# A change to a kernel

A Trainium2 kernel in Tile for eight cores. Each change is traced through the code before it is run; then its result is given, and at the end why.

## The inputs

From the reference program:

~~~python
kernel_name = 'mk_conv_preact_d2_conv_nhwc1024_r4_c8eeff'
~~~

The reference program's inputs, by name, type and shape, before any split over the cores:

~~~text
x: bfloat16 [32, 16, 16, 256]
L0_conv_Wq: bfloat16 [256, 256]
L0_conv_Wk: bfloat16 [256, 256]
L0_conv_Wv: bfloat16 [256, 256]
L0_conv_bv: bfloat16 [256]
L0_conv_Wo: bfloat16 [256, 256]
L0_conv_bo: bfloat16 [256]
L0_conv_logit_scale: bfloat16 [16, 1, 1]
L0_conv_cpb_w1: bfloat16 [128, 2]
L0_conv_cpb_b1: bfloat16 [128]
L0_conv_cpb_w2: bfloat16 [16, 128]
L1_conv_w_qkv0: bfloat16 [256, 768]
L1_conv_w_out0: bfloat16 [256, 256]
L1_conv_w_qkv1: bfloat16 [256, 768]
L1_conv_w_out1: bfloat16 [256, 256]
~~~

## The kernel

This version passes the check below.

~~~python
import math
from contextlib import ExitStack
import numpy as np
import ml_dtypes
from concourse.kernels.custom_comms.operand import get_peer_info
from concourse.libnrt import ArmIdentity
from concourse import mybir
import concourse.bass as bass
F32 = mybir.dt.float32
BF = mybir.dt.bfloat16
AF = mybir.ActivationFunctionType
ALU = mybir.AluOpType
NI = 4
SKEW = 3
P2P = (2, 3)
NODE = 128
PAS = {a.logical: a.pa for a in (ArmIdentity(i, n=NODE) for i in range(NODE))}
SAFE = 4.0
def input_shard_spec():
    return {"x": (("core_a", "core_b", "hbm"), None, None, None)}
def _consts():
    p = np.arange(128)
    cols = {}
    parts = []
    n = 0
    def add(name, a):
        nonlocal n
        full = np.zeros((128, a.shape[1]), np.float32)
        full[: a.shape[0]] = a
        cols[name] = (n, a.shape[1])
        n += a.shape[1]
        parts.append(full)
    q = np.arange(128)
    w, r, c = q // 64, (q // 8) % 8, q % 8
    src = r * 16 + (8 * w + c + 4) % 16
    P1 = np.zeros((128, 128))
    P1[src, q] = 1
    add("P1", P1)
    add("ident", np.eye(128))
    add("P2", P1.T)
    ss = np.zeros((128, 2, 32))
    for ch in range(2):
        for j in range(32):
            ss[:, ch, j] = (j % 16) == ch * 8 + p // 16
    add("ss", ss.reshape(128, 64))
    bd = ((p[:, None] % 32) // 16 == np.arange(32)[None, :] // 16) / 16.0
    add("bd", bd)
    vm = np.zeros((128, 2, 256))
    for s in range(2):
        vm[:, s, :] = (((p // 16) % 2) == s)[:, None]
    add("vm", vm.reshape(128, 512))
    m = np.zeros((16, 16), np.int32)
    cnt = 0
    for hs in ((0, -8), (-8, -4), (-4, None)):
        for ws in ((0, -8), (-8, -4), (-4, None)):
            m[hs[0] : hs[1], ws[0] : ws[1]] = cnt
            cnt += 1
    m = m.reshape(2, 8, 2, 8).transpose(0, 2, 1, 3).reshape(2, 2, 64)
    wm = np.zeros((2, 64, 2, 64))
    for t in range(2):
        for ww in range(2):
            wm[ww, :, t, :] = m[t, ww][:, None] == m[t, ww][None, :]
    add("wm", wm.reshape(128, 128))
    bi = np.zeros((64, 2, 2, 128))
    hc = p // 16
    for ch in range(2):
        for par in range(2):
            for j in range(32):
                bi[j, ch, par] = (hc + ch * 8 == j % 16) & (hc % 2 == par)
        for j in range(16):
            bi[32 + j, ch, 0] = hc + ch * 8 == j
    add("bi", bi.reshape(64, 512))
    add("one2", np.ones((2, 128)))
    qd = ((q // 8) % 8 // 4) * 2 + (q % 8) // 4
    ga = np.zeros((128, 128))
    for g in range(4):
        for ww in range(2):
            ga[32 * g + 8 * ww] = w == ww
            for k in range(4):
                ga[32 * g + 8 * ww + 1 + k] = (w == ww) & (qd == k)
    add("ga", ga)
    cb = np.concatenate(parts, 1).astype(ml_dtypes.bfloat16)
    grp = (p[:, None] // 8 == p[None, :] // 8).astype(np.float32)
    G = grp / 8.0
    v = np.arange(7, -8, -1, dtype=np.float32) / 7 * 8.0
    f = np.sign(v) * np.log2(np.abs(v) + 1.0) / 3.0
    f = np.broadcast_to(f, (128, 15))
    mk = np.zeros((128, 4))
    for k in range(2):
        mk[:, k] = (p // 16) % 2 == k
        mk[:, 2 + k] = (p // 32) % 2 == k
    cf = np.concatenate([G, mk], 1).astype(np.float32)
    f = np.array(f, np.float32)
    pen = np.zeros((128, 2, 4, 64))
    qd = qd[:64]
    for t in range(2):
        for ww in range(2):
            for k in range(4):
                ok = wm[ww, np.argmax(qd == k), t, :]
                for g in range(4):
                    pen[32 * g + 8 * ww + 1 + k, t] = (ok - 1) * 4096.0
    pen = pen.reshape(128, 512).astype(ml_dtypes.bfloat16)
    return cb, cols, cf, pen, f
def kernel(tc, ins, outs):
    nc = tc.nc
    out = outs[0]
    x = ins["x"]
    cb_np, cols, cf_np, pen_np, f_np = _consts()
    cb_d = nc.inline_tensor(cb_np, name="cb_tab")
    cf_d = nc.inline_tensor(cf_np, name="cf_tab")
    f_d = nc.inline_tensor(f_np, name="f_tab")
    pen_d = nc.inline_tensor(pen_np, name="pen_tab")
    with ExitStack() as es:
        const = es.enter_context(tc.sbuf_pool(name="const", bufs=1))
        big = es.enter_context(tc.sbuf_pool(name="big", bufs=1))
        wk = es.enter_context(tc.sbuf_pool(name="wk", bufs=1))
        sm = es.enter_context(tc.sbuf_pool(name="sm", bufs=8))
        ps = es.enter_context(tc.psum_pool(name="ps", bufs=4))
        pS = es.enter_context(tc.psum_pool(name="pS", bufs=1))
        x_sb = const.tile([128, NI, 2, 256], BF, name="x_sb")
        cb = const.tile([128, cb_np.shape[1]], BF, name="cb")
        cf = const.tile([128, cf_np.shape[1]], F32, name="cf")
        w4 = const.tile([128, 4, 2, 256], BF, name="w4")
        xf = x.rearrange("b h w c -> (h w) b c")
        def ld_x(eng, dst, b0, b1, part):
            if part == 0:
                eng.dma_start(out=dst[:, b0:b1, 0, :], in_=xf[64:192, b0:b1])
            elif part == 1:
                eng.dma_start(out=dst[0:64, b0:b1, 1, :], in_=xf[192:256, b0:b1])
            else:
                eng.dma_start(out=dst[64:128, b0:b1, 1, :], in_=xf[0:64, b0:b1])
        def ld_w(eng, dst, i):
            nm_ = ["Wq", "Wk", "Wv", "Wo"][i]
            eng.dma_start(out=dst[:, i, :, :], in_=ins["L0_conv_" + nm_].rearrange("(a p) i -> p a i", p=128))
        def ld_small(engs, small):
            ls, w1, b1, w2, f15 = small
            engs[0].dma_start(out=w1[:], in_=ins["L0_conv_cpb_w1"][:, :])
            engs[1].dma_start(out=b1[:], in_=ins["L0_conv_cpb_b1"].rearrange("(p o) -> p o", o=1))
            engs[0].dma_start(out=f15[:], in_=f_d[:, :])
            engs[2].dma_start(out=ls[0:16, :], in_=ins["L0_conv_logit_scale"].rearrange("h a b -> h (a b)"))
            engs[3].dma_start(out=w2[:], in_=ins["L0_conv_cpb_w2"][:, :])
        def small_tiles(pool, tag):
            return [
                pool.tile([p, n], dt, name=nm_, tag=nm_ if tag is None else f"{tag}{nm_}")
                for p, n, nm_, dt in (
                    (16, 1, "ls", BF),
                    (128, 2, "w1", BF),
                    (128, 1, "b1", BF),
                    (16, 128, "w2", BF),
                    (128, 15, "f15", F32),
                )
            ]
        tc.mark_branch_hint_location("row_maxima", "LikelyTaken", [mybir.EngineType.PE])
        small = small_tiles(const, None)
        lsr = const.tile([1, 16], BF, name="lsr")
        bv = const.tile([128, 2], BF, name="bv")
        bo = const.tile([1, 256], BF, name="bo")
        nc.sync.dma_start(out=lsr[:], in_=ins["L0_conv_logit_scale"].rearrange("h a b -> (a b) h"))
        nc.scalar.dma_start(out=cb[:, 0:256], in_=cb_d[:, 0:256])
        ld_x(nc.sync, x_sb, 0, 1, 0)
        ld_x(nc.scalar, x_sb, 0, 1, 1)
        ld_x(nc.sync, x_sb, 0, 1, 2)
        nc.scalar.preload_act_table_set("natural_log_exp_and_others")
        ld_small([nc.gpsimd, nc.gpsimd, nc.gpsimd, nc.gpsimd], small)
        nc.gpsimd.dma_start(out=cf[:], in_=cf_d[:, :])
        ld_w(nc.sync, w4, 0)
        ld_w(nc.scalar, w4, 1)
        for i in range(3):
            ld_x(nc.sync, x_sb, 1, 2, i)
        ld_w(nc.scalar, w4, 2)
        nc.sync.dma_start(out=cb[:, 256:], in_=cb_d[:, 256:])
        for i in range(3):
            ld_x(nc.sync, x_sb, 2, NI, i)
        ld_w(nc.sync, w4, 3)
        nc.gpsimd.dma_start(out=bv[:], in_=ins["L0_conv_bv"].rearrange("(c p) -> p c", p=128))
        nc.gpsimd.dma_start(out=bo[:], in_=ins["L0_conv_bo"].rearrange("(o c) -> o c", o=1))
        wqkv = const.tile([128, 2, 2, 768], BF, name="wqkv")
        wout = const.tile([128, 2, 2, 256], BF, name="wout")
        for i in range(2):
            nc.sync.dma_start(out=wqkv[:, i, :, :], in_=ins[f"L1_conv_w_qkv{i}"].rearrange("(k p) o -> p k o", p=128))
        for i in range(2):
            nc.sync.dma_start(out=wout[:, i, :, :], in_=ins[f"L1_conv_w_out{i}"].rearrange("(k p) o -> p k o", p=128))
        class K:
            pass
        def views(cb, cf, x, w4, small):
            def C(name):
                o, n = cols[name]
                return cb[:, o : o + n]
            K.ident, K.P1, K.P2, K.bd, K.one2, K.ga = C("ident"), C("P1"), C("P2"), C("bd"), C("one2"), C("ga")
            K.ssm = C("ss").rearrange("p (c j) -> p c j", c=2)
            K.vm = C("vm").rearrange("p (s c) -> p s c", s=2)
            K.wm = C("wm").rearrange("p (t n) -> p t n", t=2)
            K.bi = C("bi").rearrange("p (c a n) -> p c a n", c=2, a=2)
            K.G1, K.mq = cf[:, 0:128], cf[:, 130:132]
            K.x, K.w4 = x, w4
            K.ls, K.w1, K.b1, K.w2, K.f15 = small
        wz = const.tile([128, 512], BF, name="wz")
        nc.vector.memset(wz[:], 0.0)
        pw = ps.tile([128, 512], F32, name="pw", tag="mm")
        for i in range(5):
            nc.tensor.matmul(pw[:], wz[:, 0:128], wz[:], start=True, stop=True)
        epsb = const.tile([128, 1], F32, name="epsb")
        nc.vector.memset(epsb[:], 1e-5)
        c40 = const.tile([128, 1], F32, name="c40")
        nc.vector.memset(c40[:], 40.0)
        marks = {}
        m8 = const.tile([128, 1], F32, name="m8")
        nc.vector.memset(m8[:], -8.0)
        lsf = const.tile([64, 1], F32, name="lsf")
        nc.vector.memset(lsf[:], 8.0 * math.log(2.0))
        nm = const.tile([128, NI, 512], BF, name="nm")
        nc.vector.memset(nm[:], 0.0)
        lmax = const.tile([1, 1], F32, name="lmax")
        nc.vector.tensor_reduce(lmax[:], lsr[:], axis=mybir.AxisListType.X, op=ALU.max)
        flag = const.tile([1, 1], mybir.dt.int32, name="flag")
        nc.vector.tensor_scalar(flag[:], lmax[:], SAFE, None, op0=ALU.is_gt)
        wT = const.tile([128, 2, 4, 256], BF, name="wT")
        def weight_T(i):
            pt = ps.tile([128, 2, 256], BF, name="pt", tag="mm")
            for k in range(2):
                for a in range(2):
                    nc.tensor.transpose(pt[:, k, a * 128 : (a + 1) * 128], K.w4[:, i, a, k * 128 : (k + 1) * 128], K.ident)
            if i % 2:
                nc.scalar.copy(wT[:, :, i, :], pt[:])
            else:
                nc.vector.tensor_copy(wT[:, :, i, :], pt[:])
        E = const.tile([128, 4, 2, 4, 64], BF, name="E")
        th = const.tile([128, 16, 64], F32, name="th")
        def log_scale():
            nc.vector.tensor_scalar(
                lsf[0:16, :], K.ls[:], math.log(100.0), 8.0 * math.log(2.0), op0=ALU.min, op1=ALU.add
            )
        def setup_sigma(loop=False):
            w1f = const.tile([128, 3], F32, name="w1f", tag="w1f")
            nc.vector.tensor_copy(w1f[:, 0:2], K.w1[:])
            nc.vector.tensor_copy(w1f[:, 2:3], K.b1[:])
            pre = const.tile([128, 15, 15], F32, name="pre", tag="pre")
            pre2 = const.tile([128, 15, 15], F32, name="pre2", tag="pre2")
            nc.vector.tensor_scalar(
                pre[:], K.f15[:].unsqueeze(2).to_broadcast([128, 15, 15]), w1f[:, 0:1], w1f[:, 2:3], op0=ALU.mult, op1=ALU.add
            )
            nc.vector.scalar_tensor_tensor(
                pre2[:], K.f15[:].unsqueeze(1).to_broadcast([128, 15, 15]), w1f[:, 1:2], pre[:], op0=ALU.mult, op1=ALU.add
            )
            hT = const.tile([128, 8, 15, 8], BF, name="hT", tag="hT")
            for cn in range(8):
                if cn % 2:
                    nc.scalar.activation(hT[:, cn], pre2[:, :, 7 - cn : 15 - cn], AF.Relu)
                else:
                    nc.vector.tensor_scalar_max(hT[:, cn], pre2[:, :, 7 - cn : 15 - cn], 0.0)
            w2p = ps.tile([128, 16], BF, name="w2p", tag="mm")
            nc.tensor.transpose(w2p[:], K.w2[:], K.ident[0:16, 0:16])
            w2T = const.tile([128, 16], BF, name="w2T", tag="w2T")
            nc.vector.tensor_copy(w2T[:], w2p[:])
            yield
            thv = th[:].rearrange("p (g c a) n -> p c g a n", g=4, c=2)
            if loop:
                with tc.For_i(0, 8, 1) as rn:
                    hs = wk.tile([128, 8, 8, 8], BF, name="hs", tag="B1")
                    nc.vector.tensor_copy(hs[:], hT[:, :, bass.ds(7 - rn, 8), :])
                    pb = ps.tile([128, 8, 16], F32, name="pb", tag="mm")
                    for cn in range(8):
                        for w in range(2):
                            nc.tensor.matmul(
                                pb[w * 64 : w * 64 + 64, cn, :],
                                hs[:, cn].rearrange("p a b -> p (a b)"),
                                w2T[:],
                                start=True,
                                stop=True,
                            )
                    for c in range(2):
                        nc.vector.tensor_scalar(
                            thv[:, c, :, :, bass.ds(rn * 8, 8)],
                            pb[:].rearrange("p n (c g a) -> p c g a n", c=2, g=4)[:, c],
                            -40.0,
                            40.0,
                            op0=ALU.max,
                            op1=ALU.add,
                        )
            for half in range(0 if loop else 2):
                pb = ps.tile([128, 32, 16], F32, name="pb", tag="mm")
                for nn in range(32):
                    n = half * 32 + nn
                    rn, cn = n // 8, n % 8
                    lt = hT[:, cn, 7 - rn : 15 - rn, :].rearrange("p a b -> p (a b)")
                    for w in range(2):
                        marks["pb"] = nc.tensor.matmul(pb[w * 64 : w * 64 + 64, nn, :], lt, w2T[:], start=True, stop=True)
                for c in range(2):
                    nc.scalar.activation(
                        thv[:, c, :, :, half * 32 : half * 32 + 32],
                        pb[:].rearrange("p n (c g a) -> p c g a n", c=2, g=4)[:, c],
                        AF.Relu,
                        bias=c40[:],
                    )
            yield
            yield
            yield
            with ExitStack() as order:
                if not loop:
                    order.enter_context(tc.issue_after(marks["a"].ins))
                for hv in [slice(0, 16)] if loop else [slice(0, 8), slice(8, 16)]:
                    thf = th[:, hv].rearrange("p h n -> p (h n)")
                    nc.scalar.activation(thf, thf, AF.Exp, scale=-1.0, bias=c40[:])
                    nc.scalar.activation(thf, thf, AF.Ln, bias=1.0)
                    nc.scalar.activation(thf, thf, AF.Exp, scale=-1.0)
        def setup_E():
            yield from setup_sigma()
            e0 = const.tile([128, 4, 4, 64], BF, name="e0")
            for hv in (slice(0, 2), slice(2, 4)):
                nc.scalar.activation(
                    e0[:, hv].rearrange("p g c n -> p (g c n)"),
                    th[:, hv.start * 4 : hv.stop * 4].rearrange("p h n -> p (h n)"),
                    AF.Exp,
                    scale=16.0,
                    bias=m8[:],
                )
                for g in range(hv.start, hv.stop):
                    for t in range(2):
                        nc.gpsimd.tensor_tensor(
                            E[:, g, t], e0[:, g], K.wm[:, t].unsqueeze(1).to_broadcast([128, 4, 64]), op=ALU.mult
                        )
            yield
        xc = const.tile([128, NI, 2, 256], F32, name="xc")
        def setup_c():
            bvb = const.tile([128, 2, 128], BF, name="bvb")
            nc.gpsimd.tensor_copy(bvb[:], bv[:].unsqueeze(2).to_broadcast([128, 2, 128]))
            cp = ps.tile([128, 256], F32, name="cp", tag="mm")
            for k in range(2):
                nc.tensor.matmul(cp[:], bvb[:, k, :], wT[:, k, 3, :], start=(k == 0), stop=False)
            nc.tensor.matmul(cp[:], K.one2[0:1, :], bo[:], start=False, stop=True)
            cs = const.tile([128, 256], F32, name="cs")
            nc.scalar.copy(cs[:], cp[:])
            for i in range(NI):
                nc.gpsimd.tensor_add(xc[:, i], x_sb[:, i], cs[:].unsqueeze(1).to_broadcast([128, 2, 256]))
        vaug = [const.tile([128, 2, 16, 17], BF, name=f"vaug{i}") for i in range(NI)]
        every = big.tile([128, NI, 8, 512], BF, name="every")
        o_all = big.tile([128, NI, 2, 256], BF, name="o_all")
        def group_norm_T(src_tok, perm, b):
            pt = ps.tile([128, 2, 256], BF, name="pt2", tag="mm")
            for k in range(2):
                for t in range(2):
                    nc.tensor.transpose(
                        pt[:, k, t * 128 : (t + 1) * 128], src_tok[:, t, k * 128 : (k + 1) * 128], perm
                    )
            xT = wk.tile([128, 2, 256], BF, name="xT", tag=f"A{b}")
            nc.vector.tensor_copy(xT[:], pt[:])
            yield
            st = sm.tile([128, 2, 6], F32, name="st")
            ag = sm.tile([128, 2, 2], F32, name="ag")
            sv = sm.tile([128, 2, 1], F32, name="sv")
            for k in range(2):
                nc.vector.bn_stats(st[:, k], xT[:, k, :])
            for k in range(2):
                nc.vector.bn_aggr(ag[:, k], st[:, k])
            nc.vector.tensor_mul(sv[:], ag[:, :, 0:1], ag[:, :, 0:1])
            nc.vector.tensor_add(ag[:, :, 1:2], ag[:, :, 1:2], sv[:])
            gp = ps.tile([128, 2, 2], F32, name="gp", tag="mm")
            with ExitStack() as order:
                if "pb" in marks:
                    order.enter_context(tc.issue_after(marks.pop("pb").ins))
                nc.tensor.matmul(gp[:].rearrange("p a b -> p (a b)"), K.G1, ag[:].rearrange("p a b -> p (a b)"), start=True, stop=True)
            yield
            mm = sm.tile([128, 2], F32, name="mm_")
            m2 = sm.tile([128, 2], F32, name="m2")
            a = sm.tile([128, 2], F32, name="a")
            nc.scalar.copy(mm[:], gp[:, :, 0])
            nc.scalar.square(m2[:], gp[:, :, 0])
            nc.vector.tensor_sub(m2[:], gp[:, :, 1], m2[:])
            nc.scalar.activation(m2[:], m2[:], AF.Ln, bias=epsb[:])
            marks["a"] = nc.scalar.activation(a[:], m2[:], AF.Exp, scale=-0.5)
            xn = wk.tile([128, 2, 256], BF, name="xn", tag=f"B{b}")
            for k in range(2):
                nc.vector.tensor_scalar(
                    xn[:, k, :], xT[:, k, :], mm[:, k : k + 1], a[:, k : k + 1], op0=ALU.subtract, op1=ALU.mult
                )
            yield
            return xn
        def values(b, xn):
            va = vaug[b]
            pv = ps.tile([128, 2, 256], F32, name="pv", tag="mm")
            for t in range(2):
                for k in range(2):
                    nc.tensor.matmul(
                        pv[:, t, :], xn[:, k, t * 128 : (t + 1) * 128], wT[:, k, 2, :], start=(k == 0), stop=(k == 1)
                    )
            nc.scalar.copy(va[:, :, :, 0:16], pv[:].rearrange("p t (h e) -> p t h e", h=16))
        def front(b, with_v, xi):
            xn = yield from group_norm_T(xi, K.P1, b)
            qk = wk.tile([128, 2, 2, 256], BF, name="qk", tag=f"F{b}")
            for i in range(2):
                pq = ps.tile([128, 2, 256], F32, name="pq", tag="mm")
                for mch in range(2):
                    for k in range(2):
                        nc.tensor.matmul(
                            pq[:, mch, :], wT[:, k, i, mch * 128 : (mch + 1) * 128], xn[:, k, :], start=(k == 0), stop=(k == 1)
                        )
                nc.scalar.copy(qk[:, i], pq[:])
            sq = wk.tile([128, 2, 2, 256], BF, name="sq", tag=f"G{b}")
            for i in range(2):
                (nc.gpsimd if with_v and b else nc.vector).tensor_mul(sq[:, i], qk[:, i], qk[:, i])
            yield
            if with_v:
                values(b, xn)
                yield
            if b == 0 and with_v:
                log_scale()
            pss = ps.tile([64, 256], F32, name="pss", tag="mm")
            for i in range(2):
                for k in range(2):
                    nc.tensor.matmul(pss[i * 32 : i * 32 + 32, :], K.ssm[:, k, :], sq[:, i, k, :], start=(k == 0), stop=(k == 1))
            r = wk.tile([64, 256], BF, name="r", tag=f"R{b}")
            rl = wk.tile([64, 256], F32, name="rl", tag=f"D{b}")
            nc.vector.tensor_scalar_max(rl[:], pss[:], 1e-24)
            nc.scalar.activation(rl[:], rl[:], AF.Ln, scale=65536.0)
            nc.scalar.activation(r[:], rl[:], AF.Exp, scale=-0.5, bias=lsf[:])
            yield
            qh = wk.tile([128, 2, 2, 256], BF, name="qh", tag=f"G{b}")
            kh = wk.tile([128, 2, 256], BF, name="kh", tag=f"C{b}")
            prk = ps.tile([128, 2, 256], F32, name="prk", tag="mm")
            for c in range(2):
                nc.tensor.matmul(prk[:, c, :], K.bi[32:48, c, 0, :], r[32:48, :], start=True, stop=True, tile_position=(32, 0))
            nc.vector.tensor_mul(kh[:], qk[:, 1], prk[:])
            for c in range(2):
                prq = ps.tile([128, 2, 256], F32, name="prq", tag="mm")
                for a in range(2):
                    nc.tensor.matmul(prq[:, a, :], K.bi[0:16, c, a, :], r[0:16, :], start=True, stop=True, tile_position=(0, 0))
                nc.vector.tensor_mul(qh[:, c], qk[:, 0, c, :].unsqueeze(1).to_broadcast([128, 2, 256]), prq[:])
            yield
            S = [pS.tile([128, 2, 2, 2, 64], F32, name=f"S{g}") for g in range(4)]
            if with_v:
                for g in range(4):
                    nc.tensor.matmul(
                        S[g][:].rearrange("p t c a n -> p (t c a n)"),
                        K.ga[g * 32 : g * 32 + 32, :],
                        nm[g * 32 : g * 32 + 32, b, :],
                        start=True,
                        stop=False,
                        tile_position=(g * 32, 0),
                    )
            for c in range(2):
                for t in range(2):
                    for w in range(2):
                        o = t * 128 + w * 64
                        for g in range(4):
                            last = nc.tensor.matmul(
                                S[g][w * 64 : w * 64 + 64, t, c],
                                kh[g * 32 : g * 32 + 32, c, o : o + 64],
                                qh[g * 32 : g * 32 + 32, c, :, o : o + 64],
                                start=not with_v,
                                stop=not with_v or c + t == 2,
                                tile_position=(g * 32, w * 64),
                            )
            if with_v and b == 0:
                marks["S"] = last
            yield
            return S
        def layer0(b):
            S = yield from front(b, True, K.x[:, b])
            va = vaug[b]
            pe = wk.tile([128, 4, 512], BF, name="pe", tag=f"I{b}")
            P = wk.tile([128, 4, 2, 2, 2, 64], BF, name="P", tag=f"H{b}")
            for g in range(4):
                nc.scalar.activation(pe[:, g], S[g][:].rearrange("p t c a n -> p (t c a n)"), AF.Exp)
                nc.vector.tensor_mul(
                    P[:, g].rearrange("p t c a n -> p (t c a n)"), pe[:, g], E[:, g].rearrange("p t c n -> p (t c n)")
                )
            yield
            osb = wk.tile([128, 2, 256], BF, name="osb", tag=f"A{b}")
            for t in range(2):
                po = ps.tile([128, 16, 17], F32, name="po", tag="mm")
                for g in range(4):
                    for c in range(2):
                        for a in range(2):
                            h = c * 8 + g * 2 + a
                            for w in range(2):
                                sl = slice(w * 64, w * 64 + 64)
                                nc.tensor.matmul(
                                    po[sl, h, :],
                                    P[sl, g, t, c, a, :],
                                    va[sl, t, h, :],
                                    start=True,
                                    stop=True,
                                    tile_position=(w * 64, w * 64),
                                )
                rec = sm.tile([128, 16, 1], F32, name="rec")
                nc.vector.reciprocal(rec[:], po[:, :, 16:17])
                nc.vector.tensor_mul(
                    osb[:, t, :].rearrange("p (h e) -> p h e", h=16), po[:, :, 0:16], rec[:].to_broadcast([128, 16, 16])
                )
            yield
            pT = ps.tile([128, 2, 256], BF, name="pT", tag="mm")
            for t in range(2):
                for k in range(2):
                    nc.tensor.transpose(pT[:, k, t * 128 : (t + 1) * 128], osb[:, t, k * 128 : (k + 1) * 128], K.P2)
            oT = wk.tile([128, 2, 256], BF, name="oT", tag=f"B{b}")
            nc.vector.tensor_copy(oT[:], pT[:])
            yield
            pz = ps.tile([128, 2, 256], F32, name="pz", tag="mm")
            for t in range(2):
                for k in range(2):
                    nc.tensor.matmul(
                        pz[:, t, :], oT[:, k, t * 128 : (t + 1) * 128], wT[:, k, 3, :], start=(k == 0), stop=(k == 1)
                    )
            x1 = wk.tile([128, 2, 256], BF, name="x1", tag=f"J{b}")
            nc.vector.tensor_add(x1[:], pz[:], xc[:, b])
            yield
            return x1
        def layer1(b, x1):
            xr = yield from group_norm_T(x1, K.ident, b)
            xcl = wk.tile([128, 2, 256], BF, name="xcl", tag=f"C{b}")
            nc.gpsimd.tensor_copy(
                xcl[:].rearrange("p k (j i) -> p k j i", j=16), xr[:].rearrange("p k (i j) -> p k j i", j=16)
            )
            order = [(1, xr), (0, xcl)]
            qm = wk.tile([128, 2, 4, 256], BF, name="qm", tag=f"F{b}")
            kv = wk.tile([128, 2, 2, 512], BF, name="kv", tag=f"G{b}")
            km = wk.tile([128, 2, 2, 8, 2, 32], BF, name="km", tag=f"I{b}")
            for br, xn in order:
                for t in range(2):
                    pk = ps.tile([128, 512], F32, name="pk", tag="mm")
                    for k in range(2):
                        nc.tensor.matmul(
                            pk[:], xn[:, k, t * 128 : (t + 1) * 128], wqkv[:, br, k, 256:768], start=(k == 0), stop=(k == 1)
                        )
                    nc.scalar.copy(kv[:, br, t, :], pk[:])
                    nc.gpsimd.tensor_mul(
                        km[:, br, t],
                        kv[:, br, t, 0:256].rearrange("p (h e) -> p h e", h=8).unsqueeze(2).to_broadcast([128, 8, 2, 32]),
                        K.vm[:, :, 0:32].unsqueeze(1).to_broadcast([128, 8, 2, 32]),
                    )
                yield
                for hh in range(2):
                    pq = ps.tile([128, 2, 256], F32, name="pq1", tag="mm")
                    for hq in range(2):
                        for k in range(2):
                            nc.tensor.matmul(
                                pq[:, hq, :], wq2[:, br, k, hh * 2 + hq, :], xn[:, k, :], start=(k == 0), stop=(k == 1)
                            )
                    for s in range(2):
                        nc.scalar.activation(
                            qm[:, br, hh * 2 : hh * 2 + 2].rearrange("p h (i s j) -> p h i s j", s=2, j=16)[:, :, :, s, :],
                            pq[:].rearrange("p h (i s j) -> p h i s j", s=2, j=16)[:, :, :, s, :],
                            AF.Copy,
                            scale=K.mq[:, s : s + 1],
                        )
                yield
            M = [pS.tile([128, 2, 2, 4, 32], F32, name=f"M{g}", tag=f"S{g}") for g in range(4)]
            for br, xn in order:
                for t in range(2):
                    for hq in range(4):
                        for hp in range(2):
                            h = hq * 2 + hp
                            for g in range(4):
                                sl = slice(g * 32, g * 32 + 32)
                                nc.tensor.matmul(
                                    M[g][hp * 64 : hp * 64 + 64, br, t, hq],
                                    km[sl, br, t, h].rearrange("p s e -> p (s e)"),
                                    kv[sl, br, t, 256 + h * 32 : 288 + h * 32],
                                    start=True,
                                    stop=True,
                                    tile_position=(g * 32, hp * 64),
                                )
                yield
            Ms = wk.tile([128, 4, 2, 2, 4, 32], BF, name="Ms", tag=f"H{b}")
            for g in range(4):
                nc.vector.tensor_mul(
                    Ms[:, g].rearrange("p b t c e -> p (b t c) e"),
                    M[g][:].rearrange("p b t c e -> p (b t c) e"),
                    K.bd.unsqueeze(1).to_broadcast([128, 16, 32]),
                )
            yield
            oTs = [None, None]
            for br, xn in order:
                pO = ps.tile([128, 2, 256], F32, name="pO", tag="mm")
                for g in range(4):
                    for t in range(2):
                        o = t * 128 + g * 32
                        for hq in range(4):
                            for hp in range(2):
                                cg = (hq % 2) * 2 + hp
                                sl = slice(hp * 64, hp * 64 + 64)
                                nc.tensor.matmul(
                                    pO[cg * 32 : cg * 32 + 32, hq // 2, o : o + 32],
                                    Ms[sl, g, br, t, hq, :],
                                    qm[sl, br, hq, o : o + 32],
                                    start=True,
                                    stop=True,
                                    tile_position=(hp * 64, cg * 32),
                                )
                oT = wk.tile([128, 2, 256], BF, name=f"oT1_{br}", tag=f"{'DA'[br]}{b}")
                if br == 0:
                    nc.scalar.copy(
                        oT[:].rearrange("p k (i j) -> p k i j", j=16), pO[:].rearrange("p k (j i) -> p k i j", j=16)
                    )
                else:
                    nc.scalar.copy(oT[:], pO[:])
                oTs[br] = oT
                yield
            py = ps.tile([128, 2, 256], F32, name="py", tag="mm")
            for t in range(2):
                for j, (br, k) in enumerate([(1, 0), (1, 1), (0, 0), (0, 1)]):
                    nc.tensor.matmul(
                        py[:, t, :], oTs[br][:, k, t * 128 : (t + 1) * 128], wout[:, br, k, :], start=(j == 0), stop=(j == 3)
                    )
                if b == NI - 1:
                    nc.vector.tensor_add(o_all[:, b, t], py[:, t], x1[:, t])
            if b < NI - 1:
                nc.vector.tensor_add(o_all[:, b], py[:], x1[:])
        def run(gen):
            while True:
                try:
                    next(gen)
                except StopIteration as e:
                    return e.value
        def row_maxima():
            cb_g = wk.tile([128, cb_np.shape[1]], BF, name="cb_g", tag="G2")
            cf_g = wk.tile([128, cf_np.shape[1]], F32, name="cf_g", tag="A2")
            x_g = wk.tile([128, NI, 2, 256], BF, name="x_g", tag="H2")
            w4_g = wk.tile([128, 2, 2, 256], BF, name="w4_g", tag="I2")
            sm_g = small_tiles(wk, "g")
            nc.sync.dma_start(out=cb_g[:], in_=cb_d[:, :])
            nc.sync.dma_start(out=cf_g[:], in_=cf_d[:, :])
            for i in range(3):
                ld_x(nc.sync, x_g, 0, NI, i)
            for i in range(2):
                ld_w(nc.sync, w4_g, i)
            ld_small([nc.sync] * 4, sm_g)
            views(cb_g, cf_g, x_g, w4_g, sm_g)
            for i in range(2):
                weight_T(i)
            run(setup_sigma(True))
            log_scale()
            pen = wk.tile([128, 512], BF, name="pen", tag="D1")
            nc.sync.dma_start(out=pen[:], in_=pen_d[:, :])
            LB = [wk.tile([128, 4, 4, 64], F32, name=f"LB{t}", tag=f"{'GH'[t]}1") for t in range(2)]
            wmb = wk.tile([128, 2, 64], F32, name="wmb", tag="J1")
            nc.vector.tensor_scalar(wmb[:], K.wm, 30000.0, -30008.0, op0=ALU.mult, op1=ALU.add)
            for t in range(2):
                for g in range(4):
                    nc.vector.scalar_tensor_tensor(
                        LB[t][:, g],
                        th[:, g * 4 : g * 4 + 4, :],
                        16.0,
                        wmb[:, t].unsqueeze(1).to_broadcast([128, 4, 64]),
                        op0=ALU.mult,
                        op1=ALU.add,
                    )
            mxz = wk.tile([128, 4, 128], BF, name="mxz", tag="F1")
            nc.vector.memset(mxz[:], 0.0)
            with tc.For_i(0, NI, 1) as b:
                xi = wk.tile([128, 2, 256], BF, name="xi", tag="J2")
                nc.vector.tensor_copy(xi[:].unsqueeze(1), x_g[:, bass.ds(b, 1)])
                S = run(front(0, False, xi))
                for g in range(4):
                    tb = wk.tile([128, 2, 4, 64], BF, name="tb", tag="A1")
                    for t in range(2):
                        nc.vector.tensor_add(tb[:, t], S[g][:, t].rearrange("p c a n -> p (c a) n"), LB[t][:, g])
                    pm = ps.tile([128, 4, 128], BF, name="pm", tag="mm")
                    for tc_ in range(4):
                        nc.tensor.transpose(
                            pm[:, tc_, :],
                            tb[:].rearrange("p t (c a) n -> p (t c) (a n)", c=2)[:, tc_, :],
                            K.ident,
                        )
                    for w in range(2):
                        nc.vector.tensor_reduce(
                            mxz[:, :, 32 * g + 8 * w : 32 * g + 8 * w + 1],
                            pm[:, :, w * 64 : w * 64 + 64],
                            axis=mybir.AxisListType.X,
                            op=ALU.max,
                        )
                pn = ps.tile([128, 4, 128], F32, name="pn", tag="mm")
                for tc_ in range(4):
                    nc.tensor.matmul(pn[:, tc_, :], mxz[:, tc_, :], K.ident, start=True, stop=True)
                nc.vector.tensor_sub(
                    nm[:, bass.ds(b, 1), :], pen[:].unsqueeze(1), pn[:].rearrange("p a n -> p (a n)").unsqueeze(1)
                )
        ov = out.rearrange("(r b) h w c -> b (h w) r c", b=NI)
        def image(b):
            x1 = yield from layer0(b)
            yield from layer1(b, x1)
            stores = [[(slice(64, 192), slice(0, 128))], [(slice(192, 256), slice(0, 64)), (slice(0, 64), slice(64, 128))]]
            ev = every[:, b].rearrange("p r (t c) -> p t r c", t=2)
            parts = [slice(0, 256), slice(256, 512)] if b == NI - 1 else [slice(0, 512)]
            sems = cc.sems[b : b + len(parts)]
            oc = o_all[:, b].rearrange("p t c -> p (t c)")
            if b in P2P:
                for arm in tc.SwitchCoreId([mybir.EngineType.Pool], n=NODE):
                    rank = arm.logical % 8
                    home = get_peer_info(arm.pa, PAS[arm.logical - rank])
                    for part, sem in zip(parts, sems):
                        cc.remote_dma(
                            every[:, b, rank, part],
                            oc[:, part],
                            remote_sem=sem,
                            pid=home.peer_pid,
                            routing_id=home.peer_routing_id,
                            dma_engine_mask=home.peer_dma_mask,
                        )
                    if rank == 0:
                        senders = [PAS[arm.logical + r] for r in range(8)]
                        inc = sum(bin(get_peer_info(pa, arm.pa).peer_dma_mask).count("1") for pa in senders)
                        for part, sem in zip(parts, sems):
                            cc.wait_inc(sem, inc, acquire=[every[:, b, :, part]])
            else:
                inc = cc.remote_dma_broadcast_einops(every[:, b], oc, remote_sem=sems[0], repeat="R p f -> S p R f")
                cc.wait_inc(sems[0], inc, acquire=[every[:, b]])
            for t in range(2):
                for rows, p in stores[t]:
                    nc.sync.dma_start(out=ov[b, rows], in_=ev[p, t])
            yield
        wq2 = const.tile([128, 2, 2, 4, 128], BF, name="wq2")
        def setup_q():
            for i in range(2):
                for k in range(2):
                    nc.gpsimd.tensor_copy(
                        wq2[:, i, k].rearrange("p c (h s e) -> p (c h) s e", h=2, s=2),
                        wqkv[:, i, k, 0:256].rearrange("p (h e) -> p h e", h=8).unsqueeze(2).to_broadcast([128, 8, 2, 32]),
                    )
        def setup():
            e = setup_E()
            next(e)
            weight_T(0)
            weight_T(1)
            weight_T(2)
            yield
            yield from e
            setup_q()
        def late_setup():
            with tc.issue_after(marks["S"].ins):
                weight_T(3)
                setup_c()
            yield
        big_scale = nc.values_load(flag[0:1, 0:1], min_val=0, max_val=1)
        with tc.If(big_scale > 0, preferred_fallthrough_block=True, label="row_maxima"):
            row_maxima()
        tc.no_sync_barrier()
        views(cb, cf, x_sb, w4, small)
        for i in range(2):
            pw = ps.tile([128, 512], F32, name="pw", tag="mm")
            nc.tensor.matmul(pw[:], wz[:, 0:128], wz[:], start=True, stop=True)
        for v in vaug:
            nc.gpsimd.memset(v[:], 1.0)
        for b in P2P:
            nc.gpsimd.memset(every[:, b], 0.0)
        with tc.collective(replica_groups=[list(range(8))], shared_outs=[every[:]], sems=NI + 1) as cc:
            first = setup()
            next(first)
            gens = [(0, image(0)), (0, first), (8, late_setup())] + [(b * SKEW, image(b)) for b in range(1, NI)]
            tick = 0
            while gens:
                for st, g in list(gens):
                    if tick >= st:
                        try:
                            next(g)
                        except StopIteration:
                            gens.remove((st, g))
                tick += 1
~~~

## The check

Each version is built for the chip and then run in the instruction-level simulator with its race detector on. The run must end, and the outputs must be finite and agree with the reference within bounds. A version can fail by a data race, a semaphore race, a deadlock, NaN or inf, wrong values, a read of memory that it has not written, or a refusal by the build. The simulator fills memory that was never written with NaN and refuses most reads of bytes that still belong to an earlier tile. Tile gives a tile its slot at its first write; tiles of one tag take their slots in the order in which the code first writes them, while other ready work may be reordered; a deadlock over slots is found when the kernel is built.

## Change 1, to the kernel above

~~~diff
--- before.py
+++ after.py
@@ -11,7 +11,7 @@
 AF = mybir.ActivationFunctionType
 ALU = mybir.AluOpType
 NI = 4
-SKEW = 3
+START = (0, 3, 6, 10)
 P2P = (2, 3)
 NODE = 128
 PAS = {a.logical: a.pa for a in (ArmIdentity(i, n=NODE) for i in range(NODE))}
@@ -741,12 +741,10 @@
             nc.tensor.matmul(pw[:], wz[:, 0:128], wz[:], start=True, stop=True)
         for v in vaug:
             nc.gpsimd.memset(v[:], 1.0)
-        for b in P2P:
-            nc.gpsimd.memset(every[:, b], 0.0)
         with tc.collective(replica_groups=[list(range(8))], shared_outs=[every[:]], sems=NI + 1) as cc:
             first = setup()
             next(first)
-            gens = [(0, image(0)), (0, first), (8, late_setup())] + [(b * SKEW, image(b)) for b in range(1, NI)]
+            gens = [(0, image(0)), (0, first), (8, late_setup())] + [(START[b], image(b)) for b in range(1, NI)]
             tick = 0
             while gens:
                 for st, g in list(gens):
~~~

### Trace

1. The diff, hunk by hunk.
   - Hunk 1 replaces `SKEW = 3` by `START = (0, 3, 6, 10)`.
   - Hunk 2a deletes `for b in P2P: nc.gpsimd.memset(every[:, b], 0.0)`, which touched `every[:, 2]` and `every[:, 3]` in SBUF, 8 x 512 bf16 each per partition.
   - Hunk 2b takes start ticks from `START[b]`; image 3 moves from tick 9 to tick 10, images 1 and 2 stay at 3 and 6. The single-slot tags `S0`..`S3` and the `mm` tag see a new write order.

2. Is any `SKEW` left? Its only use was `b * SKEW` in `gens`, now replaced. `range(1, NI)` gives b = 1, 2, 3, and `START` has four entries, so indexing is sound.

3. Does the shift upset tags `S0`..`S3` (pool `pS`, bufs=1)? Counting steps in `image`: group norm takes 0-2, q/k 3, values 4, `pss` 5, `qh` 6, `S` written at 7, read into `pe` at 8, `osb` 9, `oT` 10, `x1` 11, second norm 12-14, branches 15-18, `M` written at 19-20, read at 21.
   - Image 0: S 7/8, M 19-21. Image 1: S 10/11, M 22-24. Image 2: S 13/14, M 25-27.
   - Image 3 at start 10: S written at 17, read at 18, M 29-31.
   Image 3's `S` readers are emitted at tick 18, and image 0 first writes `M` at tick 19. Lifetimes follow one another in code order, so no slot cycle arises.

4. Could the `mm` tag (bufs=4) cycle? Each `ps` tile is written and read out inside one generator step; `pt2`, `gp`, `prq`, `po` and `py` are examples. `gp` is the exception, written at step 1 and read at step 2, with one held at that boundary per image. Norm boundaries fall at local ticks 1-2 and 13-14. Image 3's are 11-12 and 23-24, image 2's 7-8 and 19-20, image 1's 4-5 and 16-17, image 0's 1-2 and 13-14. None coincide, so at most one `gp` is held and three slots serve the rest.

5. Marks and late setup: `marks["S"]` is set by image 0 at tick 7, before `late_setup` at tick 8. `xc` is emitted at tick 8, before image 0 reads it at tick 11. `marks["a"]` is used at tick 3 by `first`, well before image 3 begins. The shift closes here.

6. Semaphores: image 2 uses `cc.sems[2:3]`, image 3 uses `cc.sems[3:5]`, and `sems=NI + 1` gives five. Nothing altered.

7. Who writes `every[:, 2]` and `every[:, 3]` now? For b = 0 and 1, `remote_dma_broadcast_einops(every[:, b], oc, ...)` fills all eight rank slots on each core. For b in (2, 3) the arm takes `home = get_peer_info(arm.pa, PAS[arm.logical - rank])`, so every sender targets the rank 0 core and fills `every[:, b, rank, part]` there. On rank 0, eight senders cover r = 0..7, and image 3's two parts cover 0:256 and 256:512. Rank 0 is complete, guarded by `wait_inc`.

8. What of ranks 1 to 7? No sender names them as home. Pool `big` has bufs=1 and the tile has its own tag, and the code holds no other writer. With the memset gone, those 2 x 8 KiB per partition are never written.

9. Does anything read them there? After the if/else stands `for t in range(2): for rows, p in stores[t]: nc.sync.dma_start(out=ov[b, rows], in_=ev[p, t])`. It lies outside `if rank == 0` and outside the core switch, so all eight cores run it for b = 2 and 3. `ev` is `every[:, b]` rearranged, so on rank 1 the t = 0 store reads partitions 0-127, all ranks' first 256 columns, every byte unwritten. The zero memset was the sole source of those bytes.

10. Could the stores be harmless because only rank 0's result counts? The old zeros on ranks 1-7 suggest their values are not compared. The read of unwritten SBUF still occurs on those cores and carries the NaN fill to DRAM, which the check does not permit.

11. Weighing: the start shift closes by ticks 18 against 19. The lost initialisation is certain on every schedule on seven cores. The expected first failure is the image 2 store reading never-written `every`; NaN in an output is the same fault seen later.

Verdict before the run: it reads memory that it has not written, or goes out of bounds (chance of passing: 8 in 100).

### Result

The version read memory that it had not written, or went out of bounds.

~~~text
concourse.bass_interp.WorkerFailure: Worker process crashed during simulation: 2 (exit code 1), 3 (exit code 1), 4 (exit code 1), 5 (exit code 1), 6 (exit code 1), 7 (exit code 1)
Worker 2 raised RuntimeError: Attempt to read data for sbuf tensor every_186 (id: 36) accessed memory that's uninitialized
(The other workers' errors are in this exception's `raised`, and on stderr.)
~~~

## Trying a fix

Steps 7 to 9 already found this fault. Worker 2, with workers 3 to 7 in the same list, crashed on the uninitialized read of `every_186`: `every[:, 2]` and `every[:, 3]` are filled on rank 0 only, yet every core stores them. The deleted `memset` loop over `P2P` is the line at fault.

~~~diff
--- before.py
+++ after.py
@@ -742,4 +742,6 @@
         for v in vaug:
             nc.gpsimd.memset(v[:], 1.0)
+        for b in P2P:
+            nc.gpsimd.memset(every[:, b], 0.0)
         with tc.collective(replica_groups=[list(range(8))], shared_outs=[every[:]], sems=NI + 1) as cc:
             first = setup()
~~~

The two zero fills again write every byte of `every[:, 2]` and `every[:, 3]` before the collective opens, as in the passing kernel, so the stores on ranks 1 to 7 read zeros. What remains of the change is image 3 starting at tick 10 instead of 9. Its `S` reads at tick 18 come before image 0 writes `M` at tick 19, and no tile size changes. The small risk left is a slot cycle under the new order. Chance of passing: 92 in 100.

The patched version passed the check.

The run confirms that restoring the fill closes the fault, and that image 3's start at tick 10 passes with it; it was not run on a chip. The patch is a cure: the stored bytes get defined values on every core. It gives up the change's other part, the removal of the fills. Storing images 2 and 3 on rank 0 only is another place to mend, untested, and would leave the other cores' `out` rows unwritten.

## Why change 1 failed

The rule that decides the case is that SBUF bytes that a DMA store reads need a writer on each core that runs the store; it comes from the check and the message as printed. A peer send gives bytes only to the core that it names as home. Before the change, the zero fills protected the stores on the other cores, where no send lands for images 2 and 3.

On a chip the stores would copy stale SBUF into those cores' `out`. Whether anything uses those rows is not printed, so harm is unclear (not run).

The trace in hindsight. Steps 7 to 9 decided the case, from the home address to the store outside the core switch. Step 4 contradicts itself: it lists `gp` among the tiles that are written and read inside one generator step, and its next sentence rightly names `gp` as the exception.

Step 1 says that the tags `S0`..`S3` see a new write order. Recounted, image 3 writes `S` at tick 17 instead of 16, still after image 2's at 13 and before image 0's `M` at 19, so the order of writes on those tags up to there is unchanged.

Two points stay unshown. Step 11's "seven cores" follows from the code, but the message lists workers 2 to 7 and does not say why worker 8 is missing. Step 10's guess that other ranks' values are not compared rests on the old zeros, and its NaN reaching DRAM was not seen, since the read was refused first.

The patched version keeps `START`, and its pass bears out the conclusion of steps 3 and 4, that no slot cycle arises, for the build and the simulator.

To carry over. When an initialising memset is removed from a buffer filled by peer sends, list for each core and image who writes it and who reads it; here only rank 0 receives images 2 and 3, yet the stores run on every core.
